# Mirrored computation of the even-frequency half of the inverse correlation transform, with a sine-matrix constant and the scale buffer reduced to one

A Trainium2 kernel in raw Bass, reviewed for correctness before it was run.

## The reference

~~~python
import numpy as np
import jax
import jax.numpy as jnp
def _softmax(x, axis=-1):
    return jax.nn.softmax(x, axis=axis)
def _gelu(x):
    return jax.nn.gelu(x, approximate=True)
def _silu(x):
    return jax.nn.silu(x)
def _sigmoid(x):
    return jax.nn.sigmoid(x)
def _layernorm(x, axis=-1, eps=1e-05):
    m = jnp.mean(x, axis=axis, keepdims=True)
    v = jnp.var(x, axis=axis, keepdims=True)
    return (x - m) / jnp.sqrt(v + eps)
def _scatter_add(tgt, idx, src, axis=0):
    return tgt.at[idx].add(src)
def _segment_sum(src, seg, n):
    return jax.ops.segment_sum(src, seg, n)
kernel_name = 'mk_xattn_ffn_d1_seqx_r2_340537'
def setup_inputs(seed: int=0):
    np.random.seed(seed)
    _w = jnp.asarray
    def _rec_inputs():
        import jax
        import jax.numpy as jnp
        _rk = jax.random.key(seed)
        x = -0.000125 + 0.9999 * jax.random.normal(jax.random.fold_in(_rk, 1), (8, 512, 2048), jnp.float32)
        _lenS = 512 - jax.random.randint(jax.random.fold_in(_rk, 7), (8,), 0, max(1, 512 // 4) + 1, jnp.int32)
        _lenS2 = 512 - jax.random.randint(jax.random.fold_in(_rk, 8), (8,), 0, max(1, 512 // 4) + 1, jnp.int32)
        _ctx_4096P = jax.random.normal(jax.random.fold_in(_rk, 11), (8, 16, 2048), jnp.float32)
        _ctx_4096c = jax.random.dirichlet(jax.random.fold_in(_rk, 511), 0.3 * jnp.ones((16,), jnp.float32), (8, 512))
        _ctx_4096t = jnp.einsum('bsk,bkd->bsd', _ctx_4096c, _ctx_4096P)
        _ctx_4096t = _ctx_4096t * jax.lax.rsqrt(jnp.mean(jnp.square(_ctx_4096t)) + 1e-12) * 0.953939
        ctx_4096 = -1.52775e-05 + 0.999936 * (_ctx_4096t + 0.3 * jax.random.normal(jax.random.fold_in(_rk, 611), (8, 512, 2048), jnp.float32))
        return (x, ctx_4096)
    x, ctx_4096 = _rec_inputs()
    def _L0_xattn_setup():
        import jax, jax.numpy as jnp
        import numpy as np
        H = 8
        C = 2
        def _autocorrelation(Q, K, V):
            B, L, D = Q.shape
            d = D // H
            q = Q.reshape(B, L, H, d).transpose(0, 2, 1, 3)
            k = K.reshape(B, L, H, d).transpose(0, 2, 1, 3)
            v = V.reshape(B, L, H, d).transpose(0, 2, 1, 3)
            qf = jnp.fft.fft(q, axis=2)
            kf = jnp.fft.fft(k, axis=2)
            corr = jnp.fft.ifft(qf * jnp.conj(kf), axis=2).real
            topk = int(C * np.log(L))
            w, idx = jax.lax.top_k(corr.transpose(0, 1, 3, 2), topk)
            w = jax.nn.softmax(w, axis=-1)
            pos = jnp.arange(L)[:, None]
            out = jnp.zeros_like(v)
            for i in range(topk):
                g = jnp.minimum(idx[:, :, None, :, i] + pos, L - 1)
                out = out + w[:, :, None, :, i] * jnp.take_along_axis(v, g, axis=2)
            return out.transpose(0, 2, 1, 3).reshape(B, L, D)
        key = jax.random.key(seed)
        k1, k2, k3 = jax.random.split(key, 3)
        B, L, D = (16, 256, 2048)
        Q = jax.random.normal(k1, (B, L, D), dtype=jnp.float32)
        K = jax.random.normal(k2, (B, L, D), dtype=jnp.float32)
        V = jax.random.normal(k3, (B, L, D), dtype=jnp.float32)
        return {'Q': Q, 'K': K, 'V': V}
    _L0_xattn_all = _L0_xattn_setup()
    _L0_xattn_in = {k: v for k, v in _L0_xattn_all.items() if k in ()}
    del _L0_xattn_all
    def _L0_ffn_setup():
        import jax, jax.numpy as jnp
        import numpy as np
        key = jax.random.key(seed)
        k = jax.random.split(key, 6)
        x = jax.random.normal(k[0], (4, 1024, 2048), jnp.float32)
        W = jax.random.normal(k[1], (2048, 2048), jnp.float32) * 0.02
        bias = jax.random.normal(k[2], (2048,), jnp.float32) * 0.02
        A = jax.random.normal(k[3], (16, 16, 2048), jnp.float32) * 0.02
        Bf = jax.random.normal(k[4], (16, 2048, 16), jnp.float32) * 0.02
        coeffs = jax.random.uniform(k[5], (16,), jnp.float32)
        scales = jnp.full((16,), 0.5, jnp.float32)
        return {'x': x, 'W': W, 'bias': bias, 'A': A, 'Bf': Bf, 'coeffs': coeffs, 'scales': scales}
    _L0_ffn_all = _L0_ffn_setup()
    _L0_ffn_in = {k: v for k, v in _L0_ffn_all.items() if k in ('W', 'bias', 'A', 'Bf', 'coeffs', 'scales')}
    del _L0_ffn_all
    return {'x': x, 'ctx_4096': ctx_4096, 'L0_ffn_W': _L0_ffn_in['W'], 'L0_ffn_bias': _L0_ffn_in['bias'], 'L0_ffn_A': _L0_ffn_in['A'], 'L0_ffn_Bf': _L0_ffn_in['Bf'], 'L0_ffn_coeffs': _L0_ffn_in['coeffs'], 'L0_ffn_scales': _L0_ffn_in['scales']}
def reference(x, ctx_4096, L0_ffn_W, L0_ffn_bias, L0_ffn_A, L0_ffn_Bf, L0_ffn_coeffs, L0_ffn_scales):
    import jax
    import jax.numpy as jnp
    def _L0_xattn_ref(Q, K, V):
        import jax, jax.numpy as jnp
        import numpy as np
        H = 8
        C = 2
        def _autocorrelation(Q, K, V):
            B, L, D = Q.shape
            d = D // H
            q = Q.reshape(B, L, H, d).transpose(0, 2, 1, 3)
            k = K.reshape(B, L, H, d).transpose(0, 2, 1, 3)
            v = V.reshape(B, L, H, d).transpose(0, 2, 1, 3)
            qf = jnp.fft.fft(q, axis=2)
            kf = jnp.fft.fft(k, axis=2)
            corr = jnp.fft.ifft(qf * jnp.conj(kf), axis=2).real
            topk = int(C * np.log(L))
            w, idx = jax.lax.top_k(corr.transpose(0, 1, 3, 2), topk)
            w = jax.nn.softmax(w, axis=-1)
            pos = jnp.arange(L)[:, None]
            out = jnp.zeros_like(v)
            for i in range(topk):
                g = jnp.minimum(idx[:, :, None, :, i] + pos, L - 1)
                out = out + w[:, :, None, :, i] * jnp.take_along_axis(v, g, axis=2)
            return out.transpose(0, 2, 1, 3).reshape(B, L, D)
        return _autocorrelation(Q, K, V)
    def _L0_ffn_ref(x, W, bias, A, Bf, coeffs, scales):
        import jax, jax.numpy as jnp
        import numpy as np
        out = jnp.einsum('bsd,od->bso', x, W) + bias
        xa = jnp.einsum('bsd,erd->ebsr', x, A)
        w = coeffs * scales
        upd = jnp.einsum('ebsr,eor,e->bso', xa, Bf, w)
        return out + upd
    x = x + _L0_xattn_ref(_layernorm(x, axis=-1), ctx_4096, ctx_4096)
    x = x + _L0_ffn_ref(_layernorm(x, axis=-1), L0_ffn_W, L0_ffn_bias, L0_ffn_A, L0_ffn_Bf, L0_ffn_coeffs, L0_ffn_scales)
    return x
_drawn_inputs = setup_inputs
def setup_inputs(seed=0):
    import zlib
    import numpy as np
    out = dict(_drawn_inputs(seed))
    spreads = {'L0_ffn_scales': (0.5, 0.6)}
    factors = {'L0_ffn_bias': 4.778, 'L0_ffn_coeffs': 2.712}
    for name, (base, spread) in spreads.items():
        noise = np.random.default_rng([zlib.crc32(name.encode()), seed]).standard_normal(out[name].shape)
        drawn = base * np.exp(spread * noise) if base else spread * noise
        out[name] = jnp.asarray(drawn.astype(out[name].dtype))
    for name, factor in factors.items():
        out[name] = (out[name] * factor).astype(out[name].dtype)
    return out
~~~

## The kernel before

This version passed the check below.

Parts that the change does not touch are left out, as marked.

~~~python
from contextlib import ExitStack
import numpy as np
import concourse.bass as bass
from concourse import mybir
F32 = mybir.dt.float32
F16 = mybir.dt.float16
I32 = mybir.dt.int32
ALU = mybir.AluOpType
ACT = mybir.ActivationFunctionType
AX = mybir.AxisListType
T = 128
BATCH, L, D = 8, 512, 2048
TB = L // T
WC = 512
CH = 256
CHUNKS = D // CH
N = BATCH * CHUNKS
SUB = CH // T
XB, VB, LB = 3, 2, 5
LAG, KQ, WR = 14, 4, 3
UNFOLD_FROM = 8
PW, PREPARED = 4, 8
TOPK = int(2 * np.log(L))
KEPT2 = TOPK - 8
NEG = -3.0e38
EPS = 1e-5
ROWS = BATCH * L
TILES = ROWS // T
OT = D // T
DB = D // T
EXPERTS, RANK = 16, 16
ER = EXPERTS * RANK // T
W_SCALE = 2.0 ** 14
H_SCALE = 2.0 ** 10
LAG_SCALE = 2.0 ** 12
EXP_BITS = 0x7F800000
INV_BITS = 0x7F000000
ROOT_BITS = 0x5F3759DF
LINKS, TILE_LINKS, ROOT_LINKS = 12, 9, 14
# ... lines 40 to 45 left out
def transform_matrices():
# ... lines 47 to 55 left out
    signed = np.concatenate([fold, -fold[2:]])
    near = lag[T:].copy()
    near[1:] = lag[1:T]
    sums_at, parts_at = lag[:T], near
    lags = np.stack([np.cos(np.outer(sums_at, cyc)), np.sin(np.outer(parts_at, cyc)),
                     np.cos(np.outer(parts_at, neg)), np.sin(np.outer(sums_at, neg)),
                     np.zeros((T, T)), np.zeros((T, T))])
    lags[1][:, 0] = 0
    lags[1][0, 0] = -1
    lags[4][0, :] = 1
    lags[5][:, 0] = -np.cos(np.pi * sums_at)
    lags = lags.transpose(1, 0, 2)
    high = lags.astype(np.float16)
    low = (lags - high).astype(np.float16)
    inv = 2 * np.stack([[np.cos(np.outer(w, lag)), np.sin(np.outer(w, lag))] for w in (cyc, neg)]) / L
    inv[0, 0, 0] /= 2
    inv[0, 1, 0] = np.cos(np.pi * lag) / L
    out = np.stack([m.T / (half * LAG_SCALE) for m in fold])
    out[0][0] /= 2
    out[1][0] /= 2
    return {"fold": signed.transpose(1, 0, 2), "lags": np.stack([high, low], axis=1), "inv": inv.transpose(2, 0, 1, 3),
            "out": out.transpose(1, 0, 2), "ident": np.eye(T), "ident16": np.eye(T).astype(np.float16)}
def lags_of(weights):
    return weights.rearrange("p (h a l) -> p h a l", h=2, a=2)
def at_least(engine, sem, value):
    if isinstance(value, int) and value <= 0:
        return
    engine.wait_ge(sem, value)
def wait_apart(nc, engine, sem, value, cell):
    at_least(engine, sem, value)
    nc.vector.memset(cell, 0.0)
def inverse_root(nc, dve, veps, root, sq, out, gain, link, base):
    nc.vector.tensor_scalar(root.bitcast(I32), veps.bitcast(I32), -0.5, float(ROOT_BITS), ALU.mult, ALU.add
                            ).then_inc(link, 1)
# ... lines 90 to 120 left out
class Shared:
    def __init__(self, nc, ctx, x, values, consts):
        sb = lambda name, shape, dt=F32: ctx.enter_context(nc.sbuf_tensor(name, shape, dt))
        sem = lambda name: ctx.enter_context(nc.semaphore(name))
# ... lines 125 to 145 left out
    def load_fold(self, sp):
        sp.dma_start(self.fold[:], self.consts["fold"]).then_inc(self.const_in[0], 16)
    def load_matrices(self, sp):
        for name, dst in (("inv", self.inv), ("lags", self.lags), ("ident16", self.ident16), ("out", self.outm)):
            sp.dma_start(dst[:], self.consts[name]).then_inc(self.const_in[1], 16)
def columns_of(n):
    return slice((n % CHUNKS) * CH, (n % CHUNKS + 1) * CH)
# ... lines 153 to 158 left out
def flow(nc, shared, x, W, A, Bf, coeffs, scales, parts, hrow, bias, whi, wlo, wscale, out):
# ... lines 160 to 165 left out
    with ExitStack() as ctx:
        sb = lambda name, shape, dt=F32: ctx.enter_context(nc.sbuf_tensor(name, shape, dt))
        sem = lambda name: ctx.enter_context(nc.semaphore(name))
# ... lines 169 to 176 left out
        with ExitStack() as early:
            pre = lambda name, shape, dt=F32: early.enter_context(nc.sbuf_tensor(name, shape, dt))
# ... lines 179 to 182 left out
            p_lo = [pre(f"p_lo{i}", [T, D], F16) for i in range(2)]
            p_hi_t = [pre(f"p_hi_t{i}", [T, DB, T], F16) for i in range(2)]
            p_lo_t = pre("p_lo_t", [T, DB, T], F16)
        b_in_sb = w_sb[:, 2:4, :].rearrange("p a d -> p (a d)").rearrange("p (e i r) -> p e i r", e=EXPERTS, i=OT)
        bias_rows = sb("f_bias", [T, D])
        row_hi = sb("f_rowhi", [T, D], F16)
        row_lo = sb("f_rowlo", [T, D], F16)
        w_hi = [sb(f"f_whi{i}", [T, TB, KQ, T], F16) for i in range(WR)]
        w_lo = [sb(f"f_wlo{i}", [T, TB, KQ, T], F16) for i in range(WR)]
        h_hi = [sb(f"f_hhi{i}", [T, KQ, L], F16) for i in range(4)]
        h_lo = [sb(f"f_hlo{i}", [T, KQ, L], F16) for i in range(4)]
        y = [sb(f"f_y{i}", [T, TB, WC]) for i in range(2)]
        scale_sb = [sb(f"f_scale{i}", [T, WC]) for i in range(2)]
        f_bn = sb("f_bn", [T, 4, 6])
        f_mv = sb("f_mv", [T, 2])
        f_veps, f_root, f_sq, f_gain, f_shift = (
            sb(f"f_{name}", [T, 1]) for name in ("veps", "root", "sq", "gain", "shift"))
        rows = [sb(f"a_rows{i}", [T, D]) for i in range(2)]
        row_sums, minus_mean, squares = (sb(f"a_{name}", [T, 2 * TB]) for name in ("row_sums", "minus_mean", "squares"))
        root = sb("a_root", [T, TB])
        s_veps, s_root, s_sq, eps4, three_halves = (
            sb(f"a_s_{name}", [T, TB]) for name in ("veps", "root", "sq", "eps4", "three_halves"))
        bits4 = sb("a_s_bits4", [T, TB], I32)
        rows_but_0 = sb("a_rows_but_0", [T, 1])
        idle = sb("a_idle", [1, 8])
# ... lines 208 to 211 left out
        uk = [vu[i][:, 1, :, :] for i in range(2)]
        prod = sb("a_prod", [T, 4, CH])
        zu = sb("a_zu", [T, 4, CH])
        zvf = sb("a_zvf", [T, 2, 4, CH])
# ... lines 216 to 235 left out
        ps = ctx.enter_context(nc.psum_tensor("a_ps", [T, 4, 2, CH], F32))
        f_ps = ctx.enter_context(nc.psum_tensor("f_ps", [T, TB, WC], F32))
# ... lines 238 to 330 left out
        mv_done = sem("f_mv_done")
        f_var_done = sem("f_var_done")
        f_link = sem("f_link")
        f_gain_done = sem("f_gain_done")
        f_shift_done = sem("f_shift_done")
        h_done = sem("f_h_done")
        hi_done = sem("f_hi_done")
        lo_done = sem("f_lo_done")
        product_mm = sem("f_product_mm")
        y_done = sem("f_y_done")
        scale_in = [sem(f"f_scale_in{i}") for i in range(2)]
        bias_in = sem("f_bias_in")
        bias_out = [sem(f"f_bias_out{i}") for i in range(2)]
        out_out = [sem(f"f_out_out{i}") for i in range(2)]
        block = ctx.enter_context(nc.Block())
        def stats_tile(w):
            if 1 <= w <= 4:
                return w - 1
            if w >= 5 and (w - 5) % CHUNKS < 4 and (w - 5) // CHUNKS < BATCH - 2:
                return TB * ((w - 5) // CHUNKS + 1) + (w - 5) % CHUNKS
            return None
        def closed_batch(w):
            if w == 5:
                return 1
            return (w - 13) // CHUNKS + 2 if w >= 13 and (w - 13) % CHUNKS == 0 and (w - 13) // CHUNKS < BATCH - 2 else None
        def rows_job(w):
            return sum(stats_tile(i) is not None or row_tile(i) is not None for i in range(w % 2, w + 1, 2))
        def row_tile(w):
            if w >= 9 and (w - 9) % CHUNKS < 4 and (w - 9) // CHUNKS < BATCH:
                return TB * ((w - 9) // CHUNKS) + (w - 9) % CHUNKS
            return None
        def product_window(w):
            b, i = divmod(w - LAG, CHUNKS)
            return (b, i) if 0 <= b < BATCH else None
        def folded_once(n):
            return UNFOLD_FROM <= n < LAG
        def turned_by_dma(n):
            at = product_window(n)
            return n < N and at is not None
        def halved_odd(n):
            return turned_by_dma(n)
        def odd_joins(n):
            return SUB * sum(halved_odd(i) for i in range(n))
        def dma_turns(n):
            return sum(turned_by_dma(i) for i in range(n))
        def finished_group(w):
            at = product_window(w - 1)
            return 4 * at[0] + at[1] // 2 if at and at[1] % 2 else None
        @block.sync
        def _(sp):
            def load_x(n):
                if n < N:
                    at_least(sp, q_mm, 2 * (n - XB + 1))
                    shared.load_x(sp, n)
            def load_v(n):
                if n >= N:
                    return
                at_least(sp, v_mm, 2 * (n - VB + 1))
                at_least(sp, z_added, n - LB + 1)
                shared.load_v(sp, n)
            def load_rows(w):
                m, r = stats_tile(w), row_tile(w)
# ... lines 393 to 402 left out
            def turn_weights(n):
                at_least(sp, w0_mm, 2 * n)
                for part, written in enumerate((scaled, w_low)):
                    sp.wait_ge(written, SUB * (n + 1))
                    sp.dma_start_transpose(w_lag[:, part, :, :], w_row[:, part, :, :].rearrange("p g l -> p (g l)")
                                           ).then_inc(w_dma, 16)
            def store_x1(w, r):
                sp.wait_ge(row_added[w % 2], 16 * (r // 2 + 1))
# ... lines 411 to 432 left out
            def load_h(b, q):
                if b >= BATCH:
                    return
                unit_read(16 * (b - 1) + 12 + q)
                sp.wait_ge(h_out, 32 * TB * (b + 1))
                cols = slice(q * KQ * T, (q + 1) * KQ * T)
                for dst, part in ((h_hi, 0), (h_lo, 1)):
                    sp.dma_start_transpose(dst[q][:, :, :], hrow[part, b * L:(b + 1) * L, cols]).then_inc(h_in[q], 16)
            def load_bias():
                sp.wait_ge(delta_mm, TB * OT)
                sp.dma_start(bias_rows[:, :], bias.partition_broadcast(T)).then_inc(bias_in, 16)
            def load_scale(g):
                if g >= 4 * BATCH:
                    return
                cols = slice(g % 4 * WC, (g % 4 + 1) * WC)
                at_least(sp, y_done, TB * (g - 1))
                sp.dma_start(scale_sb[g % 2][:, :], wscale[cols].partition_broadcast(T)).then_inc(scale_in[g % 2], 16)
            def load_tile(n):
                if n >= OT:
                    return
                if n < 2:
                    sp.wait_ge(x_bn_done, TB)
                elif n < PW:
                    sp.wait_ge(b_packed, 2 * ER)
                else:
                    sp.wait_ge(p_lo_done, n - PW + 1)
                sp.dma_start(w_sb[:, n % PW, :], W[n * T:(n + 1) * T, :]).then_inc(pw_in[n % PW], 16)
            def turn_high(n):
                sp.wait_ge(p_hi_done, n + 1)
# ... lines 462 to 486 left out
            shared.load_matrices(sp)
            sp.dma_start(ident, shared.consts["ident"]).then_inc(shared.ident_in, 16)
            shared.load_v(sp, 1)
            shared.load_x(sp, 1)
# ... lines 491 to 504 left out
            for w in range(windows + 1):
                r, g, at = row_tile(w), finished_group(w), product_window(w)
                made = 1 < w <= PREPARED + 1
                unit = 2 * (w - LAG)
                if 0 < w <= PREPARED:
                    load_rows(w + 1)
                load_x(w + 3)
                if made:
                    turn_high(2 * w - 4)
                if at:
                    load_weights(unit + 2)
                if at and at[1] == 0 and at[0] > 0:
                    for q in range(2, 4):
                        load_h(at[0], q)
                if g is not None:
                    load_scale(g + 2)
                if row_tile(w - 1) is not None:
                    store_h(row_tile(w - 1))
                if w > PREPARED:
                    load_rows(w + 1)
                if at and at[1] == 7:
                    for q in range(2):
                        load_h(at[0] + 1, q)
                if r is not None:
                    store_x1(w, r)
                if made:
                    store_high(2 * w - 4)
                    turn_low(2 * w - 4)
                    load_tile(2 * w - 4 + PW)
                    turn_high(2 * w - 3)
                    store_low(2 * w - 4)
                if w == LAG - 1:
                    sp.wait_ge(p_hi_out, 16 * OT)
                    sp.wait_ge(p_lo_out, 16 * OT)
                    sp.wait_ge(scale_out, 16 * OT)
                    load_weights(0)
                    load_weights(1)
                    load_scale(0)
                    load_scale(1)
                if turned_by_dma(w):
                    turn_weights(w)
                if at:
                    load_weights(unit + 3)
                load_v(w + 3)
                if w == LAG - 1:
                    for q in range(4):
                        load_h(0, q)
                if w == PREPARED:
                    load_bias()
                if made:
                    store_high(2 * w - 3)
# ... lines 556 to 562 left out
                if PREPARED + 1 <= w < PREPARED + 1 + TB:
                    for n in range(TB * (w - PREPARED - 1), TB * (w - PREPARED)):
                        sp.dma_start(wscale[n * T:(n + 1) * T].unsqueeze(1), down[:, n:n + 1]).then_inc(scale_out, 16)
                if 1 <= w <= N:
                    store_parts(w - 1)
# ... lines 568 to 573 left out
        def _(pe):
# ... lines 575 to 630 left out
            def turn_weights(n):
                for part, written in enumerate((scaled, w_low)):
# ... lines 633 to 635 left out
                    for i in range(SUB * TB):
                        mm = nc.tensor.transpose(turned[:, i * T:(i + 1) * T],
                                                 w_row[:, part, i // TB, i % TB * T:(i % TB + 1) * T],
                                                 shared.ident16[:, :])
                    mm.then_inc(w_turned, 1)
            def upper_lags(n):
                if turned_by_dma(n):
                    pe.wait_ge(w_dma, 32 * dma_turns(n + 1))
                else:
                    pe.wait_ge(w_moved, 2 * (n + 1 - dma_turns(n + 1)))
                lags(0, 1, w1_mm)
            def lower_lags(n):
                if n + 1 < N:
                    pe.wait_ge(q_used, 2 * (n + 2))
                else:
                    pe.wait_ge(out_moved, n)
                lags(2, 0, w0_mm)
            def correlate(n):
                pe.wait_ge(prod_added, 2 * (n + 1))
                at_least(pe, w1_used, 2 * n)
                for g in range(SUB):
                    for cls in range(2):
                        if cls == 1 and halved_odd(n):
                            nc.tensor.matmul(corr[:, g, 2 * T:3 * T], prod[:, 3, g * T:(g + 1) * T],
                                             inv[:, 1, 1, 0:T], start=True, stop=True)
                            mm = nc.tensor.matmul(corr[:, g, 3 * T:4 * T], prod[:, 1, g * T:(g + 1) * T],
                                                  inv[:, 1, 0, T:2 * T], start=True, stop=True)
                            continue
                        for k in range(2):
                            mm = nc.tensor.matmul(corr[:, g, cls * 2 * T:(cls + 1) * 2 * T],
                                                  prod[:, 2 * k + cls, g * T:(g + 1) * T],
                                                  inv[:, cls, k, :], start=(k == 0), stop=(k == 1))
                    mm.then_inc(corr_mm, 1)
            def output(n):
                if n + 2 < N:
# ... lines 671 to 675 left out
                for j, z in enumerate((zu, zf)):
                    for i, (k0, s0, k1, s1) in enumerate(((0, 0, 3, 3), (2, 1, 1, 2))):
                        nc.tensor.matmul(ps[:, 2 + j, i, :], outm[:, k0, :], z[:, s0, :], start=True, stop=False)
                        mm = nc.tensor.matmul(ps[:, 2 + j, i, :], outm[:, k1, :], z[:, s1, :], start=False, stop=True)
                    mm.then_inc(out_mm, 1)
            def product(at, i):
                if at is None:
                    return
# ... lines 684 to 720 left out
            def fill(w, at, i):
# ... lines 722 to 727 left out
                product(at, i)
            pe.wait_ge(shared.const_in[0], 16)
            values(0)
            upper(0)
            queries(0)
            pe.wait_ge(shared.const_in[1], 16 * 4)
            pe.wait_ge(shared.ident_in, 16)
            turn_b(0)
            for w in range(windows):
# ... lines 737 to 769 left out
        def _(act):
            def copy(out, source, **how):
                return nc.scalar.activation(out, source, ACT.Copy, **how)
            def normalise(n):
                if n >= N:
                    return
                act.wait_ge(shared.x_in[n % XB], 16 * (n // XB + 1))
                at_least(act, stat_done, n // CHUNKS)
                gain = stat[:, n // CHUNKS % 2]
# ... lines 779 to 782 left out
            def double_last(n):
                if n >= N:
                    return
                act.wait_ge(shared.last_in[n % LB], 16 * (n // LB + 1))
                at_least(act, v_lowered, n)
                copy(twice[:, :], last[n % LB][:, :], scale=2.0).then_inc(doubled, 1)
            def raise_upper(n):
                act.wait_ge(w1_used, 2 * (n + 1))
                copy(tu[0:1, 0, :], last[n % LB][0:1, :], scale=L * LAG_SCALE).then_inc(u_raised, 1)
            def raise_lower(n):
                act.wait_ge(w0_used, 2 * (n + 1))
                copy(tf[0:1, 0, :], last[n % LB][0:1, :], scale=L * LAG_SCALE).then_inc(f_raised, 1)
            def statistics(w):
                m = stats_tile(w)
# ... lines 797 to 800 left out
                act.wait_ge(rows_in[w % 2], 16 * rows_job(w))
                copy(row[:, :], row[:, :], accum_out=row_sums[:, k:k + 1]).then_inc(rows_summed, 1)
                act.wait_ge(rows_summed, m + 1)
                copy(minus_mean[:, k:k + 1], row_sums[:, k:k + 1], scale=-1.0 / D).then_inc(mean_known, 1)
                act.wait_ge(mean_known, m + 1)
                nc.scalar.activation(row[:, :], row[:, :], ACT.Square, bias=minus_mean[:, k:k + 1],
                                     accum_out=squares[:, k:k + 1]).then_inc(rows_done, 1)
            def move_spectrum(n, dst, mm, moved, patched):
                act.wait_ge(mm, 2 * n + 1)
                copy(dst[:, 4:6, :], ps[:, 2, :, :])
                copy(dst[:, 0:2, :], ps[:, 2, :, :]).then_inc(moved, 1)
                act.wait_ge(mm, 2 * n + 2)
                copy(dst[:, 2, :], ps[:, 3, 0, :], scale=rows_but_0[:, 0:1])
                copy(dst[:, 3, :], ps[:, 3, 1, :])
                act.wait_ge(moved, n + 1)
                copy(dst[0:1, 4, :], ps[0:1, 3, 0, :]).then_inc(patched, 1)
            def move_values(n):
                at_least(act, w0_used, 2 * (n - 1))
                move_spectrum(n, vk[n % 2], v_mm, v_moved, v_patched)
            def move_upper(n):
                move_spectrum(n, uk[n % 2], u_mm, u_moved, u_patched)
            def move_lags(n):
                at_least(act, w0_mm, 2 * n)
                for part in range(2):
                    act.wait_ge(w_turned, 2 * (n - dma_turns(n)) + part + 1)
                    copy(w_lag[:, part, :, :].rearrange("p i c -> p (i c)"),
                         ps[:, part, :, :].rearrange("p j c -> p (j c)").bitcast(F16)).then_inc(w_moved, 1)
            def part_corr(n):
                at_least(act, out_moved, n - 1)
                for g in range(SUB):
                    act.wait_ge(corr_mm, SUB * n + g + 1)
                    if halved_odd(n):
                        copy(side[:, g, T:2 * T], corr[:, g, 3 * T:4 * T])
                        copy(side[:, g, 0:1], corr[:, g, 2 * T:2 * T + 1]).then_inc(odd_moved, 1)
                    else:
                        copy(side[:, g, :], corr[:, g, 2 * T:4 * T]).then_inc(odd_moved, 1)
            def exponents(n):
                at_least(act, kept, SUB * n)
                for g in range(SUB):
                    act.wait_ge(max_negated, SUB * n + g + 1)
                    act.wait_ge(corr_mm, SUB * (n + 1))
                    nc.scalar.activation(wts[:, g, :], corr[:, g, :], ACT.Exp, bias=minus_max[:, g:g + 1]
                                         ).then_inc(exp_done, 1)
            def copy_far(n):
                for g in range(SUB):
                    act.wait_ge(kept, SUB * n + g + 1)
                    copy(side[:, g, :].rearrange("p (h l) -> p h l", h=2), lags_of(corr[:, g, :])[:, :, 1, :]
                         ).then_inc(far_copied, 1)
            def scale(n):
                at_least(act, w_turned, 2 * (n - dma_turns(n)))
                at_least(act, w_dma, 32 * dma_turns(n))
                for g in range(SUB):
                    act.wait_ge(share_known, SUB * n + g + 1)
                    act.wait_ge(lags_folded, SUB * n + g + 1)
                    copy(w_row[:, 0, g, :], corr[:, g, :], scale=share[:, g:g + 1]).then_inc(scaled, 1)
            def copy_output(n):
                act.wait_ge(out_mm, 2 * (n + 1))
                at_least(act, out_moved, n)
                act.wait_ge(lags_folded, SUB * min(n + 2, N))
                copy(skew[:, :, :], ps[:, 2:4, 1, :]).then_inc(out_copied, 1)
            def row_normalise(w, r):
                act.wait_ge(f_shift_done, r + 1)
# ... lines 863 to 865 left out
            def row_high(w, r):
                act.wait_ge(h_done, r + 1)
                at_least(act, h_out, 32 * r)
                copy(row_hi[:, :], rows[w % 2][:, :]).then_inc(hi_done, 1)
            def tile_sums(w, n):
                act.wait_ge(pw_added, TB * (n + 1))
# ... lines 872 to 876 left out
            def tile_scaled(n):
                q = n % PW
                act.wait_ge(pw_scale_known, n + 1)
                copy(w_sb[:, q, :], w_sb[:, q, :], scale=up[n % 2][:, 0:1]).then_inc(pw_scaled, 1)
            def tile_high(n):
                act.wait_ge(pw_scaled, n + 1)
                at_least(act, p_hi_turned, 16 * (n - 1))
                at_least(act, p_lo_done, n - 1)
                copy(p_hi[n % 2][:, :], w_sb[:, n % PW, :]).then_inc(p_hi_done, 1)
            act.wait_ge(mask_set, 2)
            copy(f_shift[:, :], rows_but_0[:, :]).then_inc(table_loaded, 1)
            double_last(0)
            act.wait_ge(x_link, LINKS + 2)
# ... lines 890 to 938 left out
        def _(pool):
# ... lines 940 to 943 left out
            def fold_values(n):
                if n >= N:
                    return
                v = vs[n % VB]
                pool.wait_ge(shared.v_in[n % VB], 16 * (n // VB + 1))
                at_least(pool, u_mm, 2 * n)
                by_half = pairs(v[:, :, :])
# ... lines 951 to 980 left out
            def add_products(n):
                pool.wait_ge(q_used, 2 * (n + 1))
                add(prod[:, 0:2, :], term[:, 0:2, :], ALU.add).then_inc(prod_added, 1)
                nc.gpsimd.tensor_tensor(prod[:, 2:4, :], term[:, 2:4, :], prod[:, 2:4, :], ALU.subtract
                                        ).then_inc(prod_added, 1)
# ... lines 986 to 990 left out
            def add_lower(n):
                pool.wait_ge(w0_used, 2 * (n + 1))
                add(zv[:, 0:2, :], tw[:, 0:2, :], ALU.add)
                add(zv[:, 2:4, :], tw[:, 2:4, :], ALU.subtract).then_inc(z_paired, 1)
                add(zf[:, 2:4, :], tf[:, 2:4, :], ALU.subtract)
                pool.wait_ge(f_raised, n + 1)
# ... lines 997 to 1006 left out
            def row_low(w, r):
                pool.wait_ge(hi_done, r + 1)
                at_least(pool, h_out, 32 * r)
                nc.gpsimd.tensor_tensor(row_lo[:, :], rows[w % 2][:, :], row_hi[:, :], ALU.subtract).then_inc(lo_done, 1)
            def add_bias(r):
                pool.wait_ge(bias_in, 16)
# ... lines 1013 to 1015 left out
            def add_group(g):
# ... lines 1017 to 1019 left out
                if g == 4 * BATCH - 1:
                    for t in range(TB):
                        pool.wait_ge(y_done, TB * g + t + 1)
                        nc.gpsimd.dma_start(out[b, t * T:(t + 1) * T, cols], y[g % 2][:, t, :], accum_op=ALU.add
                                            ).then_inc(out_out[g % 2], 16)
                    return
                pool.wait_ge(y_done, TB * (g + 1))
                nc.gpsimd.dma_start(out[b, :, cols].rearrange("(i p) d -> p i d", p=T), y[g % 2][:, :, :],
                                    accum_op=ALU.add).then_inc(out_out[g % 2], 16)
# ... lines 1029 to 1068 left out
        def _(dve):
            def product(out, a, b):
                return nc.vector.tensor_tensor(out, a, b, ALU.mult)
            def twice_over(spectrum):
# ... lines 1073 to 1079 left out
            def multiply_queries(n):
# ... lines 1081 to 1085 left out
                dve.wait_ge(q_mm, 2 * n + 1)
                product(paired(prod[:, :, :]), twice_over(ps[:, 2, :, :]), paired(v[:, 0:4, :])).then_inc(q_used, 1)
                dve.wait_ge(q_mm, 2 * n + 2)
                product(paired(term), twice_over(ps[:, 3, :, :]), paired(v[:, 2:6, :])).then_inc(q_used, 1)
            def multiply_upper(n):
                u = uk[n % 2]
                at_least(dve, out_mm, 2 * n)
                dve.wait_ge(w1_mm, 2 * n + 1)
                dve.wait_ge(u_patched, n + 1)
                product(paired(zu[:, :, :]), twice_over(ps[:, 0, :, :]), paired(u[:, 0:4, :])).then_inc(w1_used, 1)
                dve.wait_ge(w1_mm, 2 * n + 2)
                product(paired(tu[:, :, :]), twice_over(ps[:, 1, :, :]), paired(u[:, 2:6, :])).then_inc(w1_used, 1)
            def multiply_lower(n):
                at_least(dve, z_added, n)
                dve.wait_ge(w0_mm, 2 * n + 1)
                product(both(zvf[:, :, :, :]), four_over(ps[:, 2, :, :]), both(vu[n % 2][:, :, 0:4, :])
                        ).then_inc(w0_used, 1)
                dve.wait_ge(w0_mm, 2 * n + 2)
                dve.wait_ge(prod_added, 2 * min(n + 2, N))
                product(both(twf[:, :, :, :]), four_over(ps[:, 3, :, :]), both(vu[n % 2][:, :, 2:6, :])
                        ).then_inc(w0_used, 1)
            def part_corr(n):
                for g in range(SUB):
                    dve.wait_ge(odd_moved, SUB * n + g + 1)
                    if halved_odd(n):
                        sines, near, far = corr[:, g, 2 * T + 1:3 * T], side[:, g, 1:T], side[:, g, T + 1:2 * T]
                        nc.vector.tensor_tensor(near, sines, far, ALU.subtract)
                        nc.vector.tensor_tensor(far, sines, far, ALU.add).then_inc(odd_joined, 1)
                        dve.wait_ge(odd_joined, odd_joins(n) + g + 1)
                    even, odd = corr[:, g, 0:2 * T], corr[:, g, 2 * T:4 * T]
                    nc.vector.tensor_tensor(odd, even, side[:, g, :], ALU.subtract)
                    nc.vector.tensor_tensor(even, even, side[:, g, :], ALU.add).then_inc(corr_folded, 1)
            def largest(n):
                for g in range(SUB):
                    wait_apart(nc, dve, corr_folded, SUB * n + g + 1, idle[:, 7 * g:7 * g + 1])
                    nc.vector.max(top_a[:, g, :], corr[:, g, :]).then_inc(top_a_found, 1)
                for g in range(SUB):
                    dve.wait_ge(top_a_found, SUB * n + g + 1)
                    nc.vector.tensor_scalar(minus_max[:, g:g + 1], top_a[:, g, 0:1], -1.0, None, ALU.mult
                                            ).then_inc(max_negated, 1)
            def choose(n):
                for g in range(SUB):
                    wait_apart(nc, dve, exp_done, SUB * n + g + 1, idle[:, 1 + g:2 + g])
                    nc.vector.match_replace(corr[:, g, :], top_a[:, g, :], corr[:, g, :], NEG).then_inc(first_marked, 1)
                for g in range(SUB):
                    wait_apart(nc, dve, first_marked, SUB * n + g + 1, idle[:, 3 + g:4 + g])
                    nc.vector.max(top_b[:, g, :], corr[:, g, :]).then_inc(top_b_found, 1)
                dve.wait_ge(top_b_found, SUB * (n + 1))
                nc.vector.memset(top_b[:, :, KEPT2:8], NEG).then_inc(top_b_cut, 1)
                wait_apart(nc, dve, top_b_cut, n + 1, idle[:, 5:6])
                for g in range(SUB):
                    nc.vector.match_replace(corr[:, g, :], top_b[:, g, :], corr[:, g, :], NEG).then_inc(all_marked, 1)
                for g in range(SUB):
                    dve.wait_ge(all_marked, SUB * n + g + 1)
# ... lines 1140 to 1191 left out
            def part_output(n):
# ... lines 1193 to 1196 left out
                nc.vector.tensor_tensor(by_sign[:, 0], even, odd, ALU.add)
                nc.vector.tensor_tensor(by_sign[:, 1], even, odd, ALU.subtract).then_inc(out_moved, 1)
            def row_statistics(w, r):
                dve.wait_ge(row_added[w % 2], 16 * (r // 2 + 1))
                for j in range(4):
                    op = nc.vector.bn_stats(f_bn[:, j, :], rows[w % 2][:, j * WC:(j + 1) * WC])
                op.then_inc(bn_done, 1)
                wait_apart(nc, dve, bn_done, r + 1, idle[:, 6:7])
# ... lines 1205 to 1208 left out
                dve.wait_ge(f_var_done, r + 1)
                at_least(dve, h_done, r)
                inverse_root_of_tile(nc, dve, f_veps[:, :], f_root[:, :], f_sq[:, :], f_gain[:, :], H_SCALE, f_link,
                                     TILE_LINKS * r).then_inc(f_gain_done, 1)
                dve.wait_ge(f_gain_done, r + 1)
                nc.vector.tensor_scalar(f_shift[:, :], f_mv[:, 0:1], f_gain[:, 0:1], -1.0, ALU.mult, ALU.mult
                                        ).then_inc(f_shift_done, 1)
            def scale_group(g):
                dve.wait_ge(scale_in[g % 2], 16 * (g // 2 + 1))
                at_least(dve, out_out[g % 2], 16 * (g // 2))
                for t in range(TB):
                    dve.wait_ge(product_mm, TB * g + t + 1)
                    product(y[g % 2][:, t, :], f_ps[:, t, :], scale_sb[g % 2][:, :]).then_inc(y_done, 1)
            def first_statistics(k, source):
                dve.wait_ge(px_in[k], 16)
                for j in range(4):
                    op = nc.vector.bn_stats(x_bn[k][:, j, :], source[:, j * WC:(j + 1) * WC])
                op.then_inc(x_bn_done, 1)
            def first_gain():
                dve.wait_ge(x_bn_done, TB)
                for k in range(TB):
                    op = nc.vector.bn_aggr(x_mv[:, k, :], x_bn[k][:, :, :].rearrange("p a s -> p (a s)"))
                op.then_inc(x_mv_done, 1)
                dve.wait_ge(x_mv_done, 1)
                veps, sq = f_ps[:, 0, 0:TB], f_ps[:, 1, 0:TB]
                nc.vector.tensor_scalar(veps, x_mv[:, :, 1], EPS, None, ALU.add).then_inc(x_var_done, 1)
                dve.wait_ge(x_var_done, 1)
# ... lines 1236 to 1245 left out
            def tile_add(n, j):
# ... lines 1247 to 1249 left out
                part = w_sb[:, n % PW, j * WC:(j + 1) * WC]
                nc.vector.tensor_tensor(part, part, f_ps[:, j, :], ALU.add).then_inc(pw_added, 1)
            def tile_scale(n):
                total_w = sums_w[n % 2]
# ... lines 1254 to 1317 left out
def program(nc, x, values, W, bias, A, Bf, coeffs, scales, consts, out):
    parts = nc.dram_tensor("parts_scratch", [BATCH, 4, T, D], F32, kind="Internal").ap()
    hrow = nc.dram_tensor("h_scratch", [2, ROWS, D], F16, kind="Internal").ap()
    whi = nc.dram_tensor("whi_scratch", [T, D // WC, DB // KQ, TB, KQ, T], F16, kind="Internal").ap()
    wlo = nc.dram_tensor("wlo_scratch", [T, D // WC, DB // KQ, TB, KQ, T], F16, kind="Internal").ap()
    wscale = nc.dram_tensor("wscale_scratch", [D], F32, kind="Internal").ap()
# ... lines 1324 to 1326 left out
_INS = ["x", "ctx_4096", "L0_ffn_W", "L0_ffn_bias", "L0_ffn_A", "L0_ffn_Bf", "L0_ffn_coeffs", "L0_ffn_scales"]
def kernel(**inputs):
# ... lines 1329 to 1332 left out
    for name in _INS:
# ... lines 1334 to 1338 left out
        args.append(nc.dram_tensor(f"in_{name}_dram", a.shape, mybir.dt.from_np(a.dtype), kind="ExternalInput").ap())
    for name, a in transform_matrices().items():
        a = np.ascontiguousarray(a if a.dtype == np.float16 else a.astype(np.float32))
        arrays[f"const_{name}_dram"] = a
        consts[name] = nc.dram_tensor(f"const_{name}_dram", a.shape, mybir.dt.from_np(a.dtype), kind="ExternalInput").ap()
    out = nc.dram_tensor("out_0_dram", (BATCH, L, D), F32, kind="ExternalOutput").ap()
# ... lines 1345 to 1348 left out
~~~

## The change

For the windows whose weights are turned by DMA, the even class of the inverse transform is computed in full only for columns 0 to T. The mirrored columns are then derived as the direct value minus twice its sine part, which one 127-column matmul against the new `sines` constant supplies. The doubled sine part is parked in the idle low half of `w_row`, read as fp32, until VectorE subtracts it. To make room in SBUF for the constant, the FFN output scale goes from two buffers to one, refilled once the previous group has been scaled.

~~~diff
--- before.py
+++ after.py
@@ -68,13 +68,16 @@
     high = lags.astype(np.float16)
     low = (lags - high).astype(np.float16)
     inv = 2 * np.stack([[np.cos(np.outer(w, lag)), np.sin(np.outer(w, lag))] for w in (cyc, neg)]) / L
     inv[0, 0, 0] /= 2
+    sines = 2 * inv[0, 1, :, 1:T]
+    sines[0] = 0
     inv[0, 1, 0] = np.cos(np.pi * lag) / L
     out = np.stack([m.T / (half * LAG_SCALE) for m in fold])
     out[0][0] /= 2
     out[1][0] /= 2
     return {"fold": signed.transpose(1, 0, 2), "lags": np.stack([high, low], axis=1), "inv": inv.transpose(2, 0, 1, 3),
+            "sines": sines,
             "out": out.transpose(1, 0, 2), "ident": np.eye(T), "ident16": np.eye(T).astype(np.float16)}
 def lags_of(weights):
     return weights.rearrange("p (h a l) -> p h a l", h=2, a=2)
 def at_least(engine, sem, value):
@@ -191,9 +194,10 @@
         w_lo = [sb(f"f_wlo{i}", [T, TB, KQ, T], F16) for i in range(WR)]
         h_hi = [sb(f"f_hhi{i}", [T, KQ, L], F16) for i in range(4)]
         h_lo = [sb(f"f_hlo{i}", [T, KQ, L], F16) for i in range(4)]
         y = [sb(f"f_y{i}", [T, TB, WC]) for i in range(2)]
-        scale_sb = [sb(f"f_scale{i}", [T, WC]) for i in range(2)]
+        scale_sb = sb("f_scale", [T, WC])
+        sines = sb("f_sines", [T, T - 1])
         f_bn = sb("f_bn", [T, 4, 6])
         f_mv = sb("f_mv", [T, 2])
         f_veps, f_root, f_sq, f_gain, f_shift = (
             sb(f"f_{name}", [T, 1]) for name in ("veps", "root", "sq", "gain", "shift"))
@@ -339,8 +343,9 @@
         product_mm = sem("f_product_mm")
         y_done = sem("f_y_done")
         scale_in = [sem(f"f_scale_in{i}") for i in range(2)]
         bias_in = sem("f_bias_in")
+        sines_in = sem("f_sines_in")
         bias_out = [sem(f"f_bias_out{i}") for i in range(2)]
         out_out = [sem(f"f_out_out{i}") for i in range(2)]
         block = ctx.enter_context(nc.Block())
         def stats_tile(w):
@@ -368,8 +373,10 @@
             at = product_window(n)
             return n < N and at is not None
         def halved_odd(n):
             return turned_by_dma(n)
+        def twice_sines(g):
+            return w_row[:, 1, g, :].bitcast(F32)[:, 1:T]
         def odd_joins(n):
             return SUB * sum(halved_odd(i) for i in range(n))
         def dma_turns(n):
             return sum(turned_by_dma(i) for i in range(n))
@@ -444,10 +451,10 @@
             def load_scale(g):
                 if g >= 4 * BATCH:
                     return
                 cols = slice(g % 4 * WC, (g % 4 + 1) * WC)
-                at_least(sp, y_done, TB * (g - 1))
-                sp.dma_start(scale_sb[g % 2][:, :], wscale[cols].partition_broadcast(T)).then_inc(scale_in[g % 2], 16)
+                at_least(sp, y_done, TB * g)
+                sp.dma_start(scale_sb[:, :], wscale[cols].partition_broadcast(T)).then_inc(scale_in[g % 2], 16)
             def load_tile(n):
                 if n >= OT:
                     return
                 if n < 2:
@@ -516,9 +523,9 @@
                 if at and at[1] == 0 and at[0] > 0:
                     for q in range(2, 4):
                         load_h(at[0], q)
                 if g is not None:
-                    load_scale(g + 2)
+                    load_scale(g + 1)
                 if row_tile(w - 1) is not None:
                     store_h(row_tile(w - 1))
                 if w > PREPARED:
                     load_rows(w + 1)
@@ -536,12 +543,12 @@
                 if w == LAG - 1:
                     sp.wait_ge(p_hi_out, 16 * OT)
                     sp.wait_ge(p_lo_out, 16 * OT)
                     sp.wait_ge(scale_out, 16 * OT)
+                    sp.dma_start(sines[:, :], shared.consts["sines"]).then_inc(sines_in, 16)
                     load_weights(0)
                     load_weights(1)
                     load_scale(0)
-                    load_scale(1)
                 if turned_by_dma(w):
                     turn_weights(w)
                 if at:
                     load_weights(unit + 3)
@@ -652,10 +659,19 @@
                 lags(2, 0, w0_mm)
             def correlate(n):
                 pe.wait_ge(prod_added, 2 * (n + 1))
                 at_least(pe, w1_used, 2 * n)
+                if halved_odd(n):
+                    pe.wait_ge(sines_in, 16)
                 for g in range(SUB):
                     for cls in range(2):
+                        if cls == 0 and halved_odd(n):
+                            for k in range(2):
+                                nc.tensor.matmul(corr[:, g, 0:T + 1], prod[:, 2 * k, g * T:(g + 1) * T],
+                                                 inv[:, 0, k, 0:T + 1], start=(k == 0), stop=(k == 1))
+                            nc.tensor.matmul(corr[:, g, T + 1:2 * T], prod[:, 2, g * T:(g + 1) * T],
+                                             sines[:, :], start=True, stop=True)
+                            continue
                         if cls == 1 and halved_odd(n):
                             nc.tensor.matmul(corr[:, g, 2 * T:3 * T], prod[:, 3, g * T:(g + 1) * T],
                                              inv[:, 1, 1, 0:T], start=True, stop=True)
                             mm = nc.tensor.matmul(corr[:, g, 3 * T:4 * T], prod[:, 1, g * T:(g + 1) * T],
@@ -826,11 +842,15 @@
                     copy(w_lag[:, part, :, :].rearrange("p i c -> p (i c)"),
                          ps[:, part, :, :].rearrange("p j c -> p (j c)").bitcast(F16)).then_inc(w_moved, 1)
             def part_corr(n):
                 at_least(act, out_moved, n - 1)
+                if halved_odd(n):
+                    at_least(act, w_turned, 2 * (n - dma_turns(n)))
+                    at_least(act, w_dma, 32 * dma_turns(n))
                 for g in range(SUB):
                     act.wait_ge(corr_mm, SUB * n + g + 1)
                     if halved_odd(n):
+                        copy(twice_sines(g), corr[:, g, T + 1:2 * T])
                         copy(side[:, g, T:2 * T], corr[:, g, 3 * T:4 * T])
                         copy(side[:, g, 0:1], corr[:, g, 2 * T:2 * T + 1]).then_inc(odd_moved, 1)
                     else:
                         copy(side[:, g, :], corr[:, g, 2 * T:4 * T]).then_inc(odd_moved, 1)
@@ -1109,9 +1129,11 @@
                     dve.wait_ge(odd_moved, SUB * n + g + 1)
                     if halved_odd(n):
                         sines, near, far = corr[:, g, 2 * T + 1:3 * T], side[:, g, 1:T], side[:, g, T + 1:2 * T]
                         nc.vector.tensor_tensor(near, sines, far, ALU.subtract)
-                        nc.vector.tensor_tensor(far, sines, far, ALU.add).then_inc(odd_joined, 1)
+                        nc.vector.tensor_tensor(far, sines, far, ALU.add)
+                        nc.vector.tensor_tensor(corr[:, g, T + 1:2 * T], corr[:, g, 1:T], twice_sines(g), ALU.subtract
+                                                ).then_inc(odd_joined, 1)
                         dve.wait_ge(odd_joined, odd_joins(n) + g + 1)
                     even, odd = corr[:, g, 0:2 * T], corr[:, g, 2 * T:4 * T]
                     nc.vector.tensor_tensor(odd, even, side[:, g, :], ALU.subtract)
                     nc.vector.tensor_tensor(even, even, side[:, g, :], ALU.add).then_inc(corr_folded, 1)
@@ -1217,9 +1239,9 @@
                 dve.wait_ge(scale_in[g % 2], 16 * (g // 2 + 1))
                 at_least(dve, out_out[g % 2], 16 * (g // 2))
                 for t in range(TB):
                     dve.wait_ge(product_mm, TB * g + t + 1)
-                    product(y[g % 2][:, t, :], f_ps[:, t, :], scale_sb[g % 2][:, :]).then_inc(y_done, 1)
+                    product(y[g % 2][:, t, :], f_ps[:, t, :], scale_sb[:, :]).then_inc(y_done, 1)
             def first_statistics(k, source):
                 dve.wait_ge(px_in[k], 16)
                 for j in range(4):
                     op = nc.vector.bn_stats(x_bn[k][:, j, :], source[:, j * WC:(j + 1) * WC])
~~~

## The check

The check is the build for the chip, then a run in the instruction-level simulator with its race detector on. The run must end, and the outputs must be finite and agree with the reference within bounds. The ways it can end:

A. it passes
B. a data race: two accesses to the same memory (SBUF, PSUM or DRAM) that nothing orders, a PSUM bank conflict among them
C. a semaphore race: a wait that different increments can meet, or an increment or clear that is not ordered with a wait and can change what the wait sees
D. deadlock or hang: instructions wait on each other for ever, whether the build finds the cycle, the simulator stops, or the run times out
E. NaN or inf turns up in an output or on the way
F. wrong values: finite, but they differ from the reference by more than the check allows
G. a read of memory that was never written or still holds another tile's data, or an access out of bounds
H. the build refuses the kernel: no space, an operand or instruction that the hardware rules do not allow, or a check of the builder such as low-precision accumulation
I. the chip stops the program with an error

## The review, before the run

**Algebra and layout of lags.** The existing odd path needs `lag[T+j] = 256 - lag[j]`, because `near` is sines minus far and `far` is sines plus far. For the even class the cosine and Nyquist terms are equal at the two lags and the sine changes sign. So `corr[1:T] - 2S` is the mirrored value in the right order. `sines` is a new array taken before the Nyquist row is written, and its row 0 is zero, so Nyquist is not subtracted. Columns 0 and T still get both matmuls. Safe.

**PSUM.** Each `g` fills one 512-column bank. The first group is closed before `sines` starts with `start=True`. The Trainium skill's PSUM page says such a start clears bits over the bank, not data, and nothing accumulates there later. `mm` is still the last class 1 matmul, so `corr_mm` covers the bank. The new VectorE op has one PSUM input.

**`twice_sines` in `w_row[:, 1]`.** The earlier readers are the turns of window n-1. ACT waits `w_turned >= 2*(n - dma_turns(n))` and `w_dma >= 32*dma_turns(n)`. At n=14 these are 28 and nothing; at n=15 they are 28 and 32. `correlate(n)` already waits `w1_used >= 2n`, which lies after those turns, so no new cycle appears. VectorE reads after `odd_moved`, which the last of ACT's three in-order copies raises. The 512 F16 values become 256 F32 and `[1:T]` fits. The widening `bitcast` is a small build risk.

**`odd_joined`.** It moves to the third op, still one per `g`, so the waited totals hold.

**`scale_sb`.** `load_scale(g)` waits `y_done >= TB*g`, so every read of group g-1 is finished. Called with g+1, it waits the same TB*(g+1) as the old call with g+2. The only added wait is at g=30, for 124, which `scale_group(30)` supplies without later SP work. `scale_in[g%2] >= 16*(g//2+1)` still counts correctly, with one DMA in flight.

**`sines_in`.** One DMA at w=13, after the preparation waits, and PE waits 16 from n=14. No dependence back on `correlate(14)` is visible.

**Addresses.** This place deserves the least trust. The `early` ExitStack closes before `bias_rows`, so the later buffers lie over the preparation buffers. Those from `bias_rows` through `scale_sb` are safe because they are first written late. `rows`, a few tensors further on, is not late: `stats_tile(1..4)` uses it from w=1, while preparation is still running.

The late-only buffers before the change were:
- bias 8 KiB, row_hi and row_lo 8
- w_hi and w_lo 24
- h_hi and h_lo 32
- y 16, scale 4

That is 92 KiB. The visible early buffers are p_lo 8, p_hi_t 8 and p_lo_t 4.

Lines 179 to 182 are not shown. The uses imply w_sb `[T, 4, D]` 32, two p_hi 8, and fp32 A and transposed B at 16 each. The total is again 92 KiB, an exact fit. A single `p_lo_t`, and `b_in_sb` made a view of `w_sb`, point to that squeeze.

After the change the late-only run is 88 + 2 + about 0.5 = 90.5 KiB. `f_bn`, `f_mv`, the small statistics tiles and `rows[0]` then slide down by about 1.5 KiB, into the tail of `p_lo_t`. `turn_low` writes `p_lo_t` by DMA in windows 2 to 10. In the same windows `load_rows` and ACT's `statistics` use `rows[0]`, and no shown semaphore orders the two. If the early set were 88 KiB or less, this would be harmless and the kernel should pass.

**Numerics.** One extra fp32 subtraction, of the kind the odd path already uses.

Chances: A 0.39, B 0.45, C 0.01, D 0.03, E 0.01, F 0.05, G 0.02, H 0.04, I 0.00.

Forecast: B

## The result

The version failed with a data race.

~~~text
RaceCondition: Single-core race (core 0)
WRITE(p_lo_t) without proper synchronization with prior op WRITE(a_rows0) which is Activation instruction #99, but this WRITE is only synchronized with Activation instructions through #98. The current op is SDMA packets on HWDGE queue of SP (qSPDynamicHW) engines 0,1,2,3,4,5,6,7,8,9,10,11,12,13,14,15 (#42 on engine 0).
Prior Instruction I-13998 : ACT Activation wait:S[p_w_summed]>=2 out=[dt.float32@a_rows0_set:[[2048, 128], [1, 2048]], dt.float32@p_sums0_set:[[1, 128], [1, 1]]] in=[dt.float32@p_w_set+4096:[[8192, 128], [1, 2048]], 0, 1, 0] func=ActivationFunctionType.Abs  update:S[p_w_summed]++1
Current Instruction I-110 :  SP DmaTransposeAnt wait:S[p_lo_done]>=1 out=[dt.float16@p_lo_t_set:[[2048, 128], [128, 16], [1, 128]]] in=[dt.float16@p_lo0_set:[[2048, 128], [1, 2048]]] tile_src_rows=16 tile_src_cols=128  update:S[p_lo_turned]+=16
~~~

## The repair

A later version passed the same check. Against the failing version:

~~~diff
--- before.py
+++ after.py
@@ -190,19 +190,19 @@
         bias_rows = sb("f_bias", [T, D])
         row_hi = sb("f_rowhi", [T, D], F16)
         row_lo = sb("f_rowlo", [T, D], F16)
         w_hi = [sb(f"f_whi{i}", [T, TB, KQ, T], F16) for i in range(WR)]
         w_lo = [sb(f"f_wlo{i}", [T, TB, KQ, T], F16) for i in range(WR)]
         h_hi = [sb(f"f_hhi{i}", [T, KQ, L], F16) for i in range(4)]
         h_lo = [sb(f"f_hlo{i}", [T, KQ, L], F16) for i in range(4)]
         y = [sb(f"f_y{i}", [T, TB, WC]) for i in range(2)]
         scale_sb = sb("f_scale", [T, WC])
-        sines = sb("f_sines", [T, T - 1])
+        sines = sb("f_sines", [T, WC])[:, 0:T - 1]
         f_bn = sb("f_bn", [T, 4, 6])
         f_mv = sb("f_mv", [T, 2])
         f_veps, f_root, f_sq, f_gain, f_shift = (
             sb(f"f_{name}", [T, 1]) for name in ("veps", "root", "sq", "gain", "shift"))
         rows = [sb(f"a_rows{i}", [T, D]) for i in range(2)]
         row_sums, minus_mean, squares = (sb(f"a_{name}", [T, 2 * TB]) for name in ("row_sums", "minus_mean", "squares"))
         root = sb("a_root", [T, TB])
         s_veps, s_root, s_sq, eps4, three_halves = (
             sb(f"a_s_{name}", [T, TB]) for name in ("veps", "root", "sq", "eps4", "three_halves"))
@@ -538,19 +538,19 @@
                     store_high(2 * w - 4)
                     turn_low(2 * w - 4)
                     load_tile(2 * w - 4 + PW)
                     turn_high(2 * w - 3)
                     store_low(2 * w - 4)
                 if w == LAG - 1:
                     sp.wait_ge(p_hi_out, 16 * OT)
                     sp.wait_ge(p_lo_out, 16 * OT)
                     sp.wait_ge(scale_out, 16 * OT)
-                    sp.dma_start(sines[:, :], shared.consts["sines"]).then_inc(sines_in, 16)
+                    sp.dma_start(sines, shared.consts["sines"]).then_inc(sines_in, 16)
                     load_weights(0)
                     load_weights(1)
                     load_scale(0)
                 if turned_by_dma(w):
                     turn_weights(w)
                 if at:
                     load_weights(unit + 3)
                 load_v(w + 3)
                 if w == LAG - 1:
@@ -663,19 +663,19 @@
                 if halved_odd(n):
                     pe.wait_ge(sines_in, 16)
                 for g in range(SUB):
                     for cls in range(2):
                         if cls == 0 and halved_odd(n):
                             for k in range(2):
                                 nc.tensor.matmul(corr[:, g, 0:T + 1], prod[:, 2 * k, g * T:(g + 1) * T],
                                                  inv[:, 0, k, 0:T + 1], start=(k == 0), stop=(k == 1))
                             nc.tensor.matmul(corr[:, g, T + 1:2 * T], prod[:, 2, g * T:(g + 1) * T],
-                                             sines[:, :], start=True, stop=True)
+                                             sines, start=True, stop=True)
                             continue
                         if cls == 1 and halved_odd(n):
                             nc.tensor.matmul(corr[:, g, 2 * T:3 * T], prod[:, 3, g * T:(g + 1) * T],
                                              inv[:, 1, 1, 0:T], start=True, stop=True)
                             mm = nc.tensor.matmul(corr[:, g, 3 * T:4 * T], prod[:, 1, g * T:(g + 1) * T],
                                                   inv[:, 1, 0, T:2 * T], start=True, stop=True)
                             continue
                         for k in range(2):
                             mm = nc.tensor.matmul(corr[:, g, cls * 2 * T:(cls + 1) * 2 * T],
~~~

## Which parts matter

Each of these was run through the same check:

- only the part of the repair at lines 199 to 199 (from `sines = sb("f_sines", [T, T - 1])`) of the failing version: passed the check

## Why

**Fault.** Every buffer made by `pre` belongs to the `early` ExitStack, which closes before `bias_rows` is allocated. Buffers made by `sb` after that point therefore reuse the preparation addresses. Nothing in the code shown states how far that reuse may go. It depends on the byte total of the buffers in front of those that are used while the preparation still runs.

**Arithmetic, per partition.** Before the change, the run from `bias_rows` through `scale_sb` was:

- `bias_rows`: 8 KiB
- `row_hi` and `row_lo`: 8 KiB
- `w_hi` and `w_lo`: 24 KiB
- `h_hi` and `h_lo`: 32 KiB
- `y`: 16 KiB
- `scale_sb`: 4 KiB

That is 92 KiB. The change replaces two 2 KiB scale buffers with one, and adds `sines = sb("f_sines", [T, T - 1])`, which is 127 × 4 = 508 bytes. The run shrinks to about 90.5 KiB. `f_bn`, `f_mv`, the small statistics tiles and then `rows[0]` all slide down by about 1.5 KiB. `rows[0]` is not a late buffer, and its start now lies inside `p_lo_t`.

**The message.** The prior operation is an ACT `Abs` that writes `a_rows0` and accumulates into `p_sums0`. It reads `p_w` at element offset 4096, which is slot 2 of `w_sb`. This is a weight-tile pass of the preparation, using `rows[0]` as its full-width output.

The current operation is SP's DMA transpose from `p_lo0` into `p_lo_t`, released by `p_lo_done` >= 1. That wait orders it only behind ACT instructions through #98, and the `Abs` is #99. While the two tensors had separate addresses, no order was needed. Once they overlap, these are two unordered writes to the same bytes.

**Repair.** `sines = sb("f_sines", [T, WC])[:, 0:T - 1]` reserves 2 KiB for the constant and uses 508 bytes of it. The run is again 88 + 2 + 2 = 92 KiB, so `rows[0]` returns to its old address, beyond `p_lo_t`. The single-part run decides this: that line alone passed.

It is a cure, because the bytes no longer overlap; it does not merely satisfy the checker. It also adds no ordering, so the layout stays as fragile as before.

The other two edits, `sines[:, :]` to `sines` in the DMA and in the matmul, have nothing to do with the fault. The passing single-part run kept the `[:, :]` forms.

The new sine path, the single scale buffer's waits and the parking of data in `w_row` needed no correction.

**Not settled.** The declarations of several early buffers are left out, so the exact end of `p_lo_t` is not printed. The runs place it above the slid start of `rows[0]`. The pass before the change fits an end at or below the old start. The message reports one conflict; others from the same slide, such as `load_rows` into `rows[0]`, are plausible but not shown. Adding a semaphore between the `Abs` and the transpose instead of the padding is not run.

## On a chip

Most likely yes: the two writes share real SBUF bytes, and the `Abs` output could land on transposed low weights before they are stored, giving wrong weights and a wrong output. This rests on the tool's message and the code, and on the Trainium skill's page "Trainium Architecture — The Big Picture", which says that engines are synchronised only by semaphores and that unsynchronised access to the same memory is a real hazard. No run on a chip is shown.

## The review in hindsight

The review forecast B and named the right cause. The deciding step was to add up the late-only buffers, 92 KiB before against 90.5 KiB after, and to see that "`rows[0]` then slide down by about 1.5 KiB, into the tail of `p_lo_t`".

It inferred the size of the early buffers whose declarations are not printed from their uses and kept A at 0.39 for that reason. This was fair, because those lines are left out.

One detail differs from the tool. The review named `load_rows` and ACT's `statistics` as the accesses that meet `turn_low`. The reported partner is an ACT `Abs` of the weight preparation that writes `a_rows0`. All but the first line of the body of `tile_sums` is left out. Its shown signature, `tile_sums(w, n)`, takes the window number as well as the tile, which hinted that it might use `rows[w % 2]`. The memory and the DMA side of the race were as the review said.

## What to carry to other kernels

When scoped buffers are freed and later allocations reuse their addresses, changing the size of one buffer can move the ones allocated after it. Sum the bytes before and after the change, and look for a buffer that slides under one still in use, even if the change never mentions it. Semaphores that sufficed for separate tensors may not order accesses to tensors that have come to overlap. If a layout depends on a byte total, check after a change whether that total still holds; the padded `sines` restores it here.
